# Attention stage: start-up of the row-maximum pipeline rescheduled across the tensor, vector and scalar queues

A Trainium2 kernel in raw Bass, reviewed for correctness before it was run.

## The reference

~~~python
import numpy as np
import jax
import jax.numpy as jnp
def _softmax(x, axis=-1):
    return jax.nn.softmax(x, axis=axis)
def _gelu(x):
    return jax.nn.gelu(x, approximate=True)
def _silu(x):
    return jax.nn.silu(x)
def _sigmoid(x):
    return jax.nn.sigmoid(x)
def _layernorm(x, axis=-1, eps=1e-05):
    m = jnp.mean(x, axis=axis, keepdims=True)
    v = jnp.var(x, axis=axis, keepdims=True)
    return (x - m) / jnp.sqrt(v + eps)
def _scatter_add(tgt, idx, src, axis=0):
    return tgt.at[idx].add(src)
def _segment_sum(src, seg, n):
    return jax.ops.segment_sum(src, seg, n)
kernel_name = 'mk_decoder_postln_d1_seqx_r8_10b8e0'
def setup_inputs(seed: int=0):
    np.random.seed(seed)
    _w = jnp.asarray
    def _rec_inputs():
        import jax
        import jax.numpy as jnp
        _rk = jax.random.key(seed)
        x = 7.22e-05 + 1 * jax.random.normal(jax.random.fold_in(_rk, 1), (16, 128, 256), jnp.float32)
        _lenS = 128 - jax.random.randint(jax.random.fold_in(_rk, 7), (16,), 0, max(1, 128 // 4) + 1, jnp.int32)
        _lenS2 = 128 - jax.random.randint(jax.random.fold_in(_rk, 8), (16,), 0, max(1, 128 // 4) + 1, jnp.int32)
        _ctx_512P = jax.random.normal(jax.random.fold_in(_rk, 11), (16, 16, 64), jnp.float32)
        _ctx_512c = jax.random.dirichlet(jax.random.fold_in(_rk, 511), 0.3 * jnp.ones((16,), jnp.float32), (16, 128))
        _ctx_512t = jnp.einsum('bsk,bkd->bsd', _ctx_512c, _ctx_512P)
        _ctx_512t = _ctx_512t * jax.lax.rsqrt(jnp.mean(jnp.square(_ctx_512t)) + 1e-12) * 0.953939
        ctx_512 = -0.000514642 + 1.00011 * (_ctx_512t + 0.3 * jax.random.normal(jax.random.fold_in(_rk, 611), (16, 128, 64), jnp.float32))
        return (x, ctx_512)
    x, ctx_512 = _rec_inputs()
    def _L0_attn_setup():
        import jax, jax.numpy as jnp
        import numpy as np
        B, L, DM = (2, 256, 256)
        EXPAND, D_STATE, D_CONV, H, CS = (2, 128, 4, 32, 32)
        D_INNER = EXPAND * DM
        HD = D_INNER // H
        N = D_STATE
        PROJ = 2 * D_INNER + 2 * H * N + H
        key = jax.random.key(seed)
        ks = jax.random.split(key, 8)
        x = jax.random.normal(ks[0], (B, L, DM), jnp.float32)
        W_in = jax.random.normal(ks[1], (PROJ, DM), jnp.float32) * 0.02
        conv_w = jax.random.normal(ks[2], (D_INNER, 1, D_CONV), jnp.float32) * 0.2
        conv_b = jnp.zeros((D_INNER,), jnp.float32)
        A_log = jnp.full((H,), jnp.log(2.0), jnp.float32)
        D_param = jnp.ones((D_INNER,), jnp.float32)
        dt_bias = jnp.zeros((H,), jnp.float32)
        W_out = jax.random.normal(ks[3], (DM, D_INNER), jnp.float32) * 0.02
        return {'x': x, 'W_in': W_in, 'conv_w': conv_w, 'conv_b': conv_b, 'A_log': A_log, 'D_param': D_param, 'dt_bias': dt_bias, 'W_out': W_out}
    _L0_attn_all = _L0_attn_setup()
    _L0_attn_in = {k: v for k, v in _L0_attn_all.items() if k in ('W_in', 'conv_w', 'conv_b', 'A_log', 'D_param', 'dt_bias', 'W_out')}
    del _L0_attn_all
    def _L0_xattn_setup():
        import jax, jax.numpy as jnp
        import numpy as np
        B, S, E = (2, 256, 256)
        QH, KVH = (32, 8)
        D = E // QH
        G = QH // KVH
        DROPOUT = 1.0
        key = jax.random.key(seed)
        k1, k2, k3 = jax.random.split(key, 3)
        q = jax.random.normal(k1, (B, S, E), dtype=jnp.float32)
        k = jax.random.normal(k2, (B, S, E // G), dtype=jnp.float32)
        v = jax.random.normal(k3, (B, S, E // G), dtype=jnp.float32)
        return {'q': q, 'k': k, 'v': v}
    _L0_xattn_all = _L0_xattn_setup()
    _L0_xattn_in = {k: v for k, v in _L0_xattn_all.items() if k in ()}
    del _L0_xattn_all
    def _L0_ffn_setup():
        import jax, jax.numpy as jnp
        import numpy as np
        NUM_EXPERTS = 8
        TOP_K = 2
        ROUTE_SCALE = 1.0
        DIM = 256
        HIDDEN = 128
        BATCH, SEQ = (4, 64)
        def _moe(x, gate, expert_bias, w1, w2, w3, shared_w1, shared_w2, shared_w3):
            bs, slen, dim = x.shape
            xt = x.reshape(-1, dim)
            scores = jax.nn.sigmoid((xt @ gate.T).astype(jnp.float32))
            _, sel = jax.lax.top_k(scores + expert_bias[None, :], TOP_K)
            top_scores = jnp.take_along_axis(scores, sel, axis=1) * ROUTE_SCALE
            flat_sel = sel.reshape(-1)
            order = jnp.argsort(flat_sel, stable=True)
            scores_sorted = top_scores.reshape(-1)[order]
            token_idx = order // TOP_K
            expert_ids = flat_sel[order]
            routed = xt[token_idx]
            routed = (routed.astype(jnp.float32) * scores_sorted[:, None]).astype(x.dtype)
            xb = routed.astype(jnp.bfloat16)
            out_r = jnp.zeros_like(routed)
            for e in range(NUM_EXPERTS):
                w1e = w1[e].astype(jnp.bfloat16)
                w2e = w2[e].astype(jnp.bfloat16)
                w3e = w3[e].astype(jnp.bfloat16)
                h = jax.nn.silu(xb @ w1e.T) * (xb @ w3e.T)
                oe = (h @ w2e.T).astype(routed.dtype)
                out_r = out_r + jnp.where((expert_ids == e)[:, None], oe, 0.0)
            hs = jax.nn.silu(xt @ shared_w1.T) * (xt @ shared_w3.T)
            out = hs @ shared_w2.T
            out = out.at[token_idx].add(out_r)
            return out.reshape(bs, slen, dim)
        key = jax.random.key(seed)
        ks = jax.random.split(key, 9)
        s = 0.02
        return {'x': jax.random.normal(ks[0], (BATCH, SEQ, DIM), jnp.float32), 'gate': jax.random.normal(ks[1], (NUM_EXPERTS, DIM), jnp.float32) * s, 'expert_bias': jnp.zeros((NUM_EXPERTS,), jnp.float32), 'w1': jax.random.normal(ks[2], (NUM_EXPERTS, HIDDEN, DIM), jnp.float32) * s, 'w2': jax.random.normal(ks[3], (NUM_EXPERTS, DIM, HIDDEN), jnp.float32) * s, 'w3': jax.random.normal(ks[4], (NUM_EXPERTS, HIDDEN, DIM), jnp.float32) * s, 'shared_w1': jax.random.normal(ks[5], (HIDDEN, DIM), jnp.float32) * s, 'shared_w2': jax.random.normal(ks[6], (DIM, HIDDEN), jnp.float32) * s, 'shared_w3': jax.random.normal(ks[7], (HIDDEN, DIM), jnp.float32) * s}
    _L0_ffn_all = _L0_ffn_setup()
    _L0_ffn_in = {k: v for k, v in _L0_ffn_all.items() if k in ('gate', 'expert_bias', 'w1', 'w2', 'w3', 'shared_w1', 'shared_w2', 'shared_w3')}
    del _L0_ffn_all
    return {'x': x, 'ctx_512': ctx_512, 'L0_attn_W_in': _L0_attn_in['W_in'], 'L0_attn_conv_w': _L0_attn_in['conv_w'], 'L0_attn_conv_b': _L0_attn_in['conv_b'], 'L0_attn_A_log': _L0_attn_in['A_log'], 'L0_attn_D_param': _L0_attn_in['D_param'], 'L0_attn_dt_bias': _L0_attn_in['dt_bias'], 'L0_attn_W_out': _L0_attn_in['W_out'], 'L0_ffn_gate': _L0_ffn_in['gate'], 'L0_ffn_expert_bias': _L0_ffn_in['expert_bias'], 'L0_ffn_w1': _L0_ffn_in['w1'], 'L0_ffn_w2': _L0_ffn_in['w2'], 'L0_ffn_w3': _L0_ffn_in['w3'], 'L0_ffn_shared_w1': _L0_ffn_in['shared_w1'], 'L0_ffn_shared_w2': _L0_ffn_in['shared_w2'], 'L0_ffn_shared_w3': _L0_ffn_in['shared_w3']}
def reference(x, ctx_512, L0_attn_W_in, L0_attn_conv_w, L0_attn_conv_b, L0_attn_A_log, L0_attn_D_param, L0_attn_dt_bias, L0_attn_W_out, L0_ffn_gate, L0_ffn_expert_bias, L0_ffn_w1, L0_ffn_w2, L0_ffn_w3, L0_ffn_shared_w1, L0_ffn_shared_w2, L0_ffn_shared_w3):
    import jax
    import jax.numpy as jnp
    def _L0_attn_ref(x, W_in, conv_w, conv_b, A_log, D_param, dt_bias, W_out):
        import jax, jax.numpy as jnp
        import numpy as np
        B, L, DM = (2, 256, 256)
        EXPAND, D_STATE, D_CONV, H, CS = (2, 128, 4, 32, 32)
        D_INNER = EXPAND * DM
        HD = D_INNER // H
        N = D_STATE
        PROJ = 2 * D_INNER + 2 * H * N + H
        b, l, _ = x.shape
        proj = x @ W_in.T
        val, gate, Bp, Cp, dt = jnp.split(proj, [D_INNER, 2 * D_INNER, 2 * D_INNER + H * N, 2 * D_INNER + 2 * H * N], axis=-1)
        vc = jax.lax.conv_general_dilated(val.transpose(0, 2, 1), conv_w, (1,), [(D_CONV - 1, 0)], dimension_numbers=('NCH', 'OIH', 'NCH'), feature_group_count=D_INNER)
        val = jax.nn.silu(vc.transpose(0, 2, 1) + conv_b)
        val = val.reshape(b, l, H, HD)
        Bp = Bp.reshape(b, l, H, N)
        Cp = Cp.reshape(b, l, H, N)
        dt = jax.nn.softplus(dt + dt_bias)
        ld = dt * -jnp.exp(A_log)
        nC = l // CS
        mask = jnp.tril(jnp.ones((CS, CS), bool))
        Dh = D_param.reshape(1, H, 1, HD)
        def chunk(h, inp):
            val_c, B_c, C_c, ld_c = inp
            cum = jnp.cumsum(ld_c, axis=1)
            cumh = cum.transpose(0, 2, 1)
            diff = jnp.where(mask, cumh[:, :, :, None] - cumh[:, :, None, :], -jnp.inf)
            CB = jnp.einsum('blhn,bmhn->bhlm', C_c, B_c)
            M = CB * jnp.exp(diff)
            val_ch = val_c.transpose(0, 2, 1, 3)
            Y = M @ val_ch + jnp.einsum('blhn,bhdn,blh->bhld', C_c, h, jnp.exp(cum)) + Dh * val_ch
            last = cum[:, -1, :]
            h_new = jnp.exp(last)[:, :, None, None] * h + jnp.einsum('blhd,blhn,blh->bhdn', val_c, B_c, jnp.exp(last[:, None, :] - cum))
            return (h_new, Y)
        inps = tuple((jnp.moveaxis(a.reshape(b, nC, CS, *a.shape[2:]), 1, 0) for a in (val, Bp, Cp, ld)))
        h0 = jnp.zeros((b, H, HD, N), jnp.float32)
        _, Ys = jax.lax.scan(chunk, h0, inps)
        Y = Ys.transpose(1, 0, 3, 2, 4).reshape(b, l, D_INNER)
        Y = Y * jax.nn.silu(gate)
        return Y @ W_out.T
    def _L0_xattn_ref(q, k, v):
        import jax, jax.numpy as jnp
        import numpy as np
        B, S, E = (2, 256, 256)
        QH, KVH = (32, 8)
        D = E // QH
        G = QH // KVH
        DROPOUT = 1.0
        b, s, _ = q.shape
        qh = q.reshape(b, s, KVH, G, D).transpose(0, 2, 3, 1, 4)
        kh = k.reshape(b, s, KVH, D).transpose(0, 2, 1, 3)
        vh = v.reshape(b, s, KVH, D).transpose(0, 2, 1, 3)
        scale = 1.0 / jnp.sqrt(jnp.float32(D))
        scores = jnp.einsum('bkgsd,bktd->bkgst', qh, kh) * scale
        attn = jax.nn.softmax(scores, axis=-1) / DROPOUT
        out = jnp.einsum('bkgst,bktd->bkgsd', attn, vh)
        return out.transpose(0, 3, 1, 2, 4).reshape(b, s, E)
    def _L0_ffn_ref(x, gate, expert_bias, w1, w2, w3, shared_w1, shared_w2, shared_w3):
        import jax, jax.numpy as jnp
        import numpy as np
        NUM_EXPERTS = 8
        TOP_K = 2
        ROUTE_SCALE = 1.0
        DIM = 256
        HIDDEN = 128
        BATCH, SEQ = (4, 64)
        def _moe(x, gate, expert_bias, w1, w2, w3, shared_w1, shared_w2, shared_w3):
            bs, slen, dim = x.shape
            xt = x.reshape(-1, dim)
            scores = jax.nn.sigmoid((xt @ gate.T).astype(jnp.float32))
            _, sel = jax.lax.top_k(scores + expert_bias[None, :], TOP_K)
            top_scores = jnp.take_along_axis(scores, sel, axis=1) * ROUTE_SCALE
            flat_sel = sel.reshape(-1)
            order = jnp.argsort(flat_sel, stable=True)
            scores_sorted = top_scores.reshape(-1)[order]
            token_idx = order // TOP_K
            expert_ids = flat_sel[order]
            routed = xt[token_idx]
            routed = (routed.astype(jnp.float32) * scores_sorted[:, None]).astype(x.dtype)
            xb = routed.astype(jnp.bfloat16)
            out_r = jnp.zeros_like(routed)
            for e in range(NUM_EXPERTS):
                w1e = w1[e].astype(jnp.bfloat16)
                w2e = w2[e].astype(jnp.bfloat16)
                w3e = w3[e].astype(jnp.bfloat16)
                h = jax.nn.silu(xb @ w1e.T) * (xb @ w3e.T)
                oe = (h @ w2e.T).astype(routed.dtype)
                out_r = out_r + jnp.where((expert_ids == e)[:, None], oe, 0.0)
            hs = jax.nn.silu(xt @ shared_w1.T) * (xt @ shared_w3.T)
            out = hs @ shared_w2.T
            out = out.at[token_idx].add(out_r)
            return out.reshape(bs, slen, dim)
        return _moe(x, gate, expert_bias, w1, w2, w3, shared_w1, shared_w2, shared_w3)
    x = _layernorm(x + _L0_attn_ref(x, L0_attn_W_in, L0_attn_conv_w, L0_attn_conv_b, L0_attn_A_log, L0_attn_D_param, L0_attn_dt_bias, L0_attn_W_out), axis=-1)
    x = _layernorm(x + _L0_xattn_ref(x, ctx_512, ctx_512), axis=-1)
    x = _layernorm(x + _L0_ffn_ref(x, L0_ffn_gate, L0_ffn_expert_bias, L0_ffn_w1, L0_ffn_w2, L0_ffn_w3, L0_ffn_shared_w1, L0_ffn_shared_w2, L0_ffn_shared_w3), axis=-1)
    return x
_drawn_inputs = setup_inputs
def setup_inputs(seed=0):
    import zlib
    import numpy as np
    out = dict(_drawn_inputs(seed))
    spreads = {'L0_attn_conv_b': (0.0, 0.8),
     'L0_attn_A_log': (0.6931471824645996, 0.6),
     'L0_attn_D_param': (1.0, 0.6),
     'L0_attn_dt_bias': (0.0, 0.8),
     'L0_ffn_expert_bias': (0.0, 0.8)}
    factors = {'L0_attn_W_in': 5.365,
     'L0_attn_conv_w': 6.102,
     'L0_attn_W_out': 4.795,
     'L0_ffn_gate': 8.0,
     'L0_ffn_w1': 8.0,
     'L0_ffn_w2': 8.0,
     'L0_ffn_w3': 8.0,
     'L0_ffn_shared_w1': 4.85,
     'L0_ffn_shared_w2': 4.775,
     'L0_ffn_shared_w3': 4.783}
    for name, (base, spread) in spreads.items():
        noise = np.random.default_rng([zlib.crc32(name.encode()), seed]).standard_normal(out[name].shape)
        drawn = base * np.exp(spread * noise) if base else spread * noise
        out[name] = jnp.asarray(drawn.astype(out[name].dtype))
    for name, factor in factors.items():
        out[name] = (out[name] * factor).astype(out[name].dtype)
    return out
~~~

## The kernel before

This version passed the check below.

Parts that the change does not touch are left out, as marked.

~~~python
from contextlib import ExitStack
import concourse.bass as bass
from concourse import mybir
ALU = mybir.AluOpType
ACT = mybir.ActivationFunctionType
AX = mybir.AxisListType
F32 = mybir.dt.float32
F32R = mybir.dt.float32r
F16 = mybir.dt.float16
BF16 = mybir.dt.bfloat16
P = 128
BATCH, L, DM, DCTX = 16, 128, 256, 64
KT = DM // P
H, HD, NST = 32, 16, 128
DI = H * HD
GROUPS = DI // P
SLOTS = H // GROUPS
TB = 4
TOK = BATCH // TB * L
NB = BATCH // TB
STEPS = GROUPS * TB
CHUNKS = 1 + SLOTS
NEVER = -1e30
EXPERTS = 8
EPS = 1e-5
PAIRS = 14
def makers(nc, ctx):
    names = {}
    def sb(name, shape, dt):
        return ctx.enter_context(nc.sbuf_tensor(name, shape, dt))
    def ps(name, shape, dt=F32):
        return ctx.enter_context(nc.psum_tensor(name, shape, dt))
    def sem(name):
        if name not in names:
            names[name] = ctx.enter_context(nc.semaphore(name))
# ... lines 36 to 48 left out
def mixer(nc, io, acc, moments):
    with ExitStack() as ctx:
# ... lines 51 to 92 left out
        def consumed(eng, name, n):
# ... lines 94 to 96 left out
            if was == "val":
                eng.wait_ge(sem("conv_step"), 4 * m + 4)
            elif was == "gate":
                eng.wait_ge(sem("gate_silu"), m + 2)
            elif was[0] == "B":
                eng.wait_ge(sem("b_evac"), 8 * m + int(was[1]) + 2)
            elif was[0] == "C":
                eng.wait_ge(sem("c_evac"), 8 * m + int(was[1]) + 3)
            elif was[0] == "O":
                eng.wait_ge(sem("acc_add"), 2 * m + int(was[1]) + 1)
            else:
                eng.wait_ge(sem("val_pad"), m + 2)
        mean_var, rstd, expo = moments
        cum_d = nc.dram_tensor("cum_scratch", (3, TB, H, TOK), BF16, kind="Internal").ap()
# ... lines 111 to 188 left out
        def _(act):
            for t in range(TB):
                act.wait_ge(sem(f"in_xt{t}"), 16)
                nc.scalar.copy(xt_hi[:, :, t, :], xt_raw[:, :, t, :]).then_inc(sem("xt_hi"), 1)
            def hi_part(g, c, first=False):
                act.wait_ge(sem(f"in_w{c}"), 16 * g + 16)
                if not first:
                    if c == 0:
                        act.wait_ge(sem("gate_proj"), TB * g)
# ... lines 198 to 224 left out
            def step(n, refill=None):
# ... lines 226 to 232 left out
                nc.scalar.activation(th_val[:], conv_h[:].rearrange("p b n -> p (b n)"), ACT.Tanh).then_inc(sem("val_tanh"), 1)
                if refill is not None:
                    hi_part(refill, 0)
                evac_b(n, 0)
# ... lines 237 to 239 left out
                evac_b(n, 1)
                if refill is not None:
                    hi_part(refill, 1)
                evac_c(n, 1)
# ... lines 244 to 249 left out
                evac_c(n, 3)
                if refill is not None:
                    hi_part(refill, 2)
                    hi_part(refill, 3)
                decays(n, 7)
                for s in range(4, SLOTS):
                    evac_b(n, s)
                    if refill is not None:
                        hi_part(refill, s)
                    evac_c(n, s)
                if refill is not None:
                    hi_part(refill, SLOTS)
            with act.Fori(0, GROUPS - 1) as g:
# ... lines 263 to 391 left out
        def _(pe):
# ... lines 393 to 433 left out
            def outputs(n, par):
# ... lines 435 to 438 left out
                for b in range(NB):
                    for q in range(4):
                        cols = slice(b * L, b * L + L)
                        mm = nc.tensor.matmul(py[32 * q:32 * q + 32, cols], val_pad[:, par, b, q, :], mt[:, par, q, cols],
                                              start=(par == 0 and b == 0), stop=(par == 1), skip_group_check=True)
                mm.then_inc(sem("y_mm"), 1)
            def out_project(n, last=False):
                pe.wait_ge(sem("in_late"), 48)
                pe.wait_ge(sem("gated"), n + 1)
                for half in range(2):
                    if not last:
                        consumed(pe, f"O{half}", n)
                    for b in range(2):
# ... lines 452 to 468 left out
                outputs(n - 1, 1)
                decay_sums(n, 2)
                project(n, "C0", 1, 1, "c_proj")
                decay_sums(n, 3)
                for s in range(1, SLOTS):
                    project(n, f"B{s}", s + 1, 0, "b_proj")
                    if s == 3:
                        decay_sums(n, 6)
                    project(n, f"C{s}", s + 1, 1, "c_proj")
                    scores(n, s - 1)
                    if s == 1:
                        decay_sums(n, 4)
                    if s == 2:
                        decay_sums(n, 5)
                        out_project(n)
                    if s == 3:
                        decay_sums(n, 7)
                        turn_values(n)
                    if s == 5:
                        outputs(n, 0)
            scores(STEPS, -1)
            outputs(STEPS - 1, 1)
            out_project(STEPS, last=True)
def attention(nc, io, acc, moments, small, w_up, w_gate, w_down):
    with ExitStack() as ctx:
        sb, ps, sem = makers(nc, ctx)
        ident = small["ident"]
        ident16 = sb("ident16", [P, P], F16)
        stats = sb("stats1", [P, NB, 6], F32)
        block_mv = sb("block_mv1", [P, NB, 2], F32)
        mean_var, rstd, expo = moments
        w_raw = sb("w_raw_e", [P, 3, EXPERTS * 2 * P], F32)
        ctx_t = sb("ctx_t", [DCTX // 2, BATCH * 2, L], F32)
        ctx_parts = sb("ctx_parts", [DCTX // 2, 2, BATCH * 2, L], F16)
        q_parts = sb("q_parts", [P, SLOTS, 8, 4, 32], F16)
        q_rows = sb("q_rows", [P, BATCH, 2, 4, L], F16)
        k_rows = sb("k_rows", [P, BATCH, 2, 4, L], F16)
        vals = sb("vals", [P, 2, 8, 32], F32)
        probs = sb("probs", [P, 8, TOK], F32)
        out_t = sb("out_t", [P, 2, TOK], F32)
        mx = sb("mx", [P, 2, 4, 8], F32)
        neg_mx = sb("neg_mx", [32, 2, L], F16)
        spare = sb("spare", [P, 2], F32)
        rsum = sb("rsum", [P, 2, 4, 4], F32)
        att = sb("att", [P, 2, P], F32)
        bank = [ps(f"bank_at{i}", [P, TOK]) for i in range(8)]
        pmax, ptr, pout, pturn = bank[0:2], bank[2:6], bank[6], bank[7]
        turned = [b[:].bitcast(F16).rearrange("p (i n) -> p i n", n=L) for b in ptr]
        pmx_t = pmax[1][0:32, 0:L]
        block = ctx.enter_context(nc.Block())
        @block.sync
        def _(sp):
            sp.dma_start(ctx_t[:], io["ctx_t"]).then_inc(sem("in_ctx"), 16)
            sp.dma_start(ident[:], io["ident"]).then_inc(sem("in_ident"), 16)
            sp.dma_start(ident16[:], io["ident16"]).then_inc(sem("in_ident"), 16)
            sp.wait_ge(sem("k_zero"), TB)
            for kv in range(4):
                sp.dma_start(k_rows[96 + 8 * kv:97 + 8 * kv, :, :, kv, :], io["ones16"]).then_inc(sem("k_load"), 16)
            for j, part in enumerate((0, 0, 1)):
                sp.wait_ge(sem("ctx_lo" if part else "ctx_hi"), 2 if part else 1)
                for kv in range(4):
                    r = 32 * j + 8 * kv
                    sp.dma_start(k_rows[r:r + 8, :, :, kv, :].rearrange("d b t n -> d (b t) n"), ctx_parts[8 * kv:8 * kv + 8, part]).then_inc(sem("k_load"), 16)
            def load_values(b, slot):
                sp.dma_start(vals[:, slot], io["vals"][bass.ds(b, 1)].rearrange("b p h d -> p (b h) d")).then_inc(sem(f"vals{slot}"), 16)
            def store_max(b, slot):
                sp.wait_ge(sem("neg_max"), b + 1)
                sp.dma_start(q_rows[96::8, bass.ds(b, 1)].rearrange("p o t g n -> p (o t g n)"), neg_mx[:, slot]).then_inc(sem(f"max_row{slot}"), 16)
            load_values(0, 0)
            load_values(1, 1)
            store_max(0, 0)
            store_max(1, 1)
            for i, w in enumerate(("w_up", "w_gate", "w_down")):
                sp.dma_start(w_raw[:, i], io[w]).then_inc(sem(f"in_{w}"), 16)
            for name in ("router", "ebias", "earlier", "s_up", "s_down"):
                sp.dma_start(small[name][:], io[name]).then_inc(sem("in_small"), 16)
            def supply(b, slot):
                store_max(b, slot)
                sp.wait_ge(sem("av_mm"), 2 * b)
                load_values(b, slot)
            with sp.Fori(1, BATCH // 2) as i:
                for slot in range(2):
                    supply(2 * i + slot, slot)
        @block.gpsimd
        def _(pool):
            for t in range(TB):
                nc.gpsimd.memset(k_rows[:, t * NB:t * NB + NB].rearrange("p b t k n -> p (b t k n)").bitcast(F32), 0.0).then_inc(sem("k_zero"), 1)
                if t == 0:
                    nc.gpsimd.memset(q_parts[:, :, :, 3, :].rearrange("p b i c -> p (b i) c"), 0.0).then_inc(sem("q_zero"), 1)
            pool.wait_ge(sem("last_var"), 1)
            r = rstd[:, BATCH - NB:]
            nc.gpsimd.tensor_tensor(r, r, expo[:, 0:NB], ALU.pow).then_inc(sem("last_rstd"), 1)
            pool.wait_ge(sem("ctx_hi"), 1)
            nc.gpsimd.tensor_tensor(ctx_parts[:, 1, BATCH:], ctx_t[:, BATCH:], ctx_parts[:, 0, BATCH:], ALU.subtract).then_inc(sem("ctx_lo"), 1)
            for i, (name, w) in enumerate((("w_up", w_up), ("w_gate", w_gate), ("w_down", w_down))):
                pool.wait_ge(sem(f"in_{name}"), 16)
                nc.gpsimd.tensor_copy(w[:], w_raw[:, i]).then_inc(sem("w_bf16"), 1)
            pool.wait_ge(sem("w_bf16"), 3)
            pool.wait_ge(sem("in_small"), 16 * 5)
            for t in range(TB - 1):
                pool.wait_ge(sem("ln_var"), t + 1)
                r = rstd[:, t * NB:t * NB + NB]
                nc.gpsimd.tensor_tensor(r, r, expo[:, 0:NB], ALU.pow).then_inc(sem("ln_rstd"), 1)
        @block.scalar
        def _(act):
            def evac_turned(b):
                act.wait_ge(sem("q_turn_mm"), b + 1)
                nc.scalar.copy(q_rows[:, b].rearrange("p t g n -> p (t g) n"), turned[b % 4]).then_inc(sem("q_rows_even"), 1)
            for b in range(BATCH):
                if b >= BATCH - NB:
                    act.wait_ge(sem("last_x"), b - (BATCH - NB) + 1)
                if b >= SLOTS:
                    act.wait_ge(sem("q_turn_mm"), b - SLOTS + 1)
                nc.scalar.copy(q_parts[:, b % SLOTS, :, 0:3:2, :],
                               acc[:, b].rearrange("p (i c) -> p i c", c=32).unsqueeze(2).broadcast_to([P, 8, 2, 32])).then_inc(sem("q_hi"), 1)
                if b % 2 == 0 and b >= 2:
                    evac_turned(b - 2)
            evac_turned(BATCH - 2)
            act.wait_ge(sem("in_ident"), 32)
            nc.scalar.activation(spare[0:1, 0:1], ident16[0:1, 0:1], ACT.Exp).then_inc(sem("probs"), 4)
            nc.scalar.copy(spare[0:1, 1:2], ident16[0:1, 0:1]).then_inc(sem("out_evac"), 1)
            def negate_max(b, slot):
                act.wait_ge(sem("mx_turn"), b + 1)
                nc.scalar.mul(neg_mx[:, slot], pmx_t, -1.0).then_inc(sem("neg_max"), 1)
            def exponential(b, i):
                act.wait_ge(sem("tr_mm"), 8 * b + i + 1)
                act.wait_ge(sem("av_mm"), 2 * b + i // 4 + 1)
                nc.scalar.activation(probs[:, i], ptr[i % 4][:], ACT.Exp, scale=float(8.0 ** -0.5)).then_inc(sem("probs"), 1)
            def evac_out(b, t):
                act.wait_ge(sem("av_mm"), 2 * b + t + 3)
                nc.scalar.copy(out_t[:, t], pout[:]).then_inc(sem("out_evac"), 1)
            def row(b, slot, first=False, last=False):
                exponential(b, 0)
                exponential(b, 1)
                if not last:
                    if not first:
                        negate_max(b + 1, 1 - slot)
                if not first:
                    evac_out(b - 1, 1)
                for i in range(2, 6):
                    exponential(b, i)
                evac_out(b, 0)
                exponential(b, 6)
                exponential(b, 7)
            negate_max(0, 0)
            negate_max(1, 1)
            row(0, 0, first=True)
            with act.Fori(0, BATCH // 2 - 1) as i:
                row(2 * i + 1, 1)
                row(2 * i + 2, 0)
            row(BATCH - 1, 1, last=True)
            evac_out(BATCH - 1, 1)
        @block.vector
        def _(dve):
            dve.sem_inc(sem("att"), 1)
            layer_norm_stats(nc, dve, sem, acc, stats, mean_var, rstd, "last", (TB - 1,))
            dve.wait_ge(sem("in_ctx"), 16)
            nc.vector.tensor_copy(ctx_parts[:, 0], ctx_t[:]).then_inc(sem("ctx_hi"), 1)
            dve.wait_ge(sem("ctx_hi"), 1)
            nc.vector.tensor_tensor(ctx_parts[:, 1, 0:BATCH], ctx_t[:, 0:BATCH], ctx_parts[:, 0, 0:BATCH], ALU.subtract).then_inc(sem("ctx_lo"), 1)
            def evac_turned(b):
                dve.wait_ge(sem("q_turn_mm"), b + 1)
                nc.vector.tensor_copy(q_rows[:, b].rearrange("p t g n -> p (t g) n"), turned[b % 4]).then_inc(sem("q_rows_odd"), 1)
            def row_max(b, slot, i, banks=pmax):
                dve.wait_ge(sem("max_mm"), 8 * b + i + 1)
                nc.vector.tensor_reduce(mx[:, slot, :, i], banks[i % len(banks)][:].rearrange("p (k n) -> p k n", k=4), AX.X, ALU.max).then_inc(sem("max_red"), 1)
            for b in range(BATCH):
                if b == BATCH - NB:
                    dve.wait_ge(sem("last_x"), NB)
                dve.wait_ge(sem("q_hi"), b + 1)
                nc.vector.tensor_tensor(q_parts[:, b % SLOTS, :, 1, :], acc[:, b].rearrange("p (i c) -> p i c", c=32), q_parts[:, b % SLOTS, :, 0, :],
                                        ALU.subtract).then_inc(sem("q_lo"), 1)
                if b == NB:
                    dve.wait_ge(sem("last_rstd"), 1)
                    for r in range(BATCH - NB, BATCH):
                        normalise_row(nc, acc, mean_var, rstd, r).then_inc(sem("last_x"), 1)
                if b % 2 == 1 and b >= 3:
                    evac_turned(b - 2)
                if b >= BATCH - 4:
                    for i in range(2):
                        row_max(0, 0, 2 * (b - (BATCH - 4)) + i)
            evac_turned(BATCH - 1)
            pturn4 = pturn[:].rearrange("p (g k c) -> p g k c", g=4, k=4)
            def invert_sums(b, t):
                dve.wait_ge(sem("turn_mm"), 2 * b + t + 1)
                nc.vector.reciprocal(rsum[:, t], pturn4[:, :, :, 8]).then_inc(sem("rsum"), 1)
            def divide(b, t):
                dve.wait_ge(sem("rsum"), 2 * b + t + 1)
                nc.vector.tensor_tensor(att[:, t].rearrange("p (g k d) -> p g k d", k=4, g=4), pturn4[:, :, :, 0:8],
                                        rsum[:, t].unsqueeze(3).broadcast_to([P, 4, 4, 8]), ALU.mult).then_inc(sem("att"), 1)
            def add_heads(b, t):
                dve.wait_ge(sem("att"), 2 * b + t + 2)
                x = acc[:, bass.ds(b, 1), t * P:t * P + P]
                nc.vector.tensor_tensor(x, x, att[:, t].unsqueeze(1), ALU.add).then_inc(sem("x_add"), 1)
            for i in range(8):
                row_max(1, 1, i, banks=pmax + ptr[0:2])
            plan = "M0 /0' M1 +0' M2 M3 s1' M4 /1' M5 +1' M6 M7 s0".split()
            def row(b, slot, first=False, ahead=True):
                for what in plan:
                    n, r = int(what[1]), b - what.endswith("'")
                    if what[0] == "M" and ahead:
                        if n == 0:
                            dve.wait_ge(sem("mx_turn"), b + 1)
                        row_max(b + 2, slot, n)
                    elif what[0] == "M":
                        i = 8 * (b - (BATCH - 2)) + n
                        if i == 0:
                            dve.wait_ge(sem("x_add"), 2 * (BATCH - NB))
                        if i < 4 * (TB - 1):
                            norm_part(nc, dve, sem, acc, stats, block_mv, mean_var, rstd, i // 4, i % 4)
                    elif what[0] != "M" and not (first and what.endswith("'")):
                        {"s": invert_sums, "/": divide, "+": add_heads}[what[0]](r, n)
            row(0, 0, first=True)
            with dve.Fori(0, BATCH // 2 - 2) as i:
                row(2 * i + 1, 1)
                row(2 * i + 2, 0)
            row(BATCH - 3, 1)
            row(BATCH - 2, 0, ahead=False)
            row(BATCH - 1, 1, ahead=False)
            divide(BATCH - 1, 0)
            add_heads(BATCH - 1, 0)
            invert_sums(BATCH - 1, 1)
            divide(BATCH - 1, 1)
            add_heads(BATCH - 1, 1)
        @block.tensor
        def _(pe):
            pe.sem_inc(sem("av_mm"), 2)
            pe.wait_ge(sem("in_ident"), 32)
            def rows(t, b):
                return t[:, bass.ds(b, 1)].rearrange("p o t g n -> p (o t g n)")
            def for_max(b, i, first=False, banks=pmax):
                t, g = i // 4, i % 4
                q = q_rows[:, bass.ds(b, 1), t, g, :].rearrange("p o n -> p (o n)")
                k = k_rows[:, bass.ds(b, 1), t].rearrange("p o k n -> p (o k n)")
                pe_wait(pe, sem("max_red"), 8 * b + i - len(banks) + 1)
                if i == 1 and not first:
                    pe.wait_ge(sem("neg_max"), b)
                nc.tensor.matmul(banks[i % len(banks)][:], q, k, start=True, stop=True).then_inc(sem("max_mm"), 1)
            def shifted(b, slot, i):
                t, kv = i // 4, i % 4
                if i == 0:
                    pe.wait_ge(sem(f"max_row{slot}"), 16 * (b // 2) + 16)
                q = q_rows[:, bass.ds(b, 1), t].rearrange("p o g n -> p (o g n)")
                k = k_rows[:, bass.ds(b, 1), t, kv, :].rearrange("p o n -> p (o n)")
                pe.wait_ge(sem("probs"), 8 * b + i + 1)
                nc.tensor.matmul(ptr[i % 4][:], k, q, start=True, stop=True).then_inc(sem("tr_mm"), 1)
            def times_values(b, slot, t):
                pe.wait_ge(sem("probs"), 8 * b + 4 * t + 8)
                pe.wait_ge(sem(f"vals{slot}"), 16 * (b // 2) + 16)
                pe.wait_ge(sem("out_evac"), 2 * b + t + 1)
                for kv in range(4):
                    mm = nc.tensor.matmul(pout[32 * kv:32 * kv + 32, :], vals[:, slot, 4 * t + kv, :], probs[:, 4 * t + kv],
                                          start=True, stop=True, skip_group_check=True)
                mm.then_inc(sem("av_mm"), 1)
            def turn_out(b, t):
                pe.wait_ge(sem("out_evac"), 2 * b + t + 2)
                pe.wait_ge(sem("att"), 2 * b + t + 1)
                for g in range(4):
                    mm = nc.tensor.transpose(pturn[:, g * L:g * L + L], out_t[:, t, g * L:g * L + L], ident[:])
                mm.then_inc(sem("turn_mm"), 1)
            def turn_max(b, slot):
                pe.wait_ge(sem("max_red"), 8 * b + 8)
                nc.tensor.transpose(pmx_t, mx[:, slot].rearrange("p k i -> p (k i)"), ident[:]).then_inc(sem("mx_turn"), 1)
            pe.wait_ge(sem("q_zero"), 1)
            for b in range(BATCH):
                pe.wait_ge(sem("q_lo"), b + 1)
                if b >= 4:
                    pe.wait_ge(sem("q_rows_odd" if b % 2 else "q_rows_even"), (b - 4) // 2 + 1)
                for i in range(8):
                    mm = nc.tensor.transpose(turned[b % 4][:, i, :], q_parts[:, b % SLOTS, i].rearrange("p j c -> p (j c)"), ident16[:])
                mm.then_inc(sem("q_turn_mm"), 1)
                if b >= BATCH - 4:
                    if b == BATCH - 4:
                        pe.wait_ge(sem("k_load"), 16 * 16)
                    for i in range(2):
                        for_max(0, 2 * (b - (BATCH - 4)) + i, first=True)
            pe.wait_ge(sem("q_rows_even"), BATCH // 2)
            pe.wait_ge(sem("q_rows_odd"), BATCH // 2)
            turn_max(0, 0)
            for i in range(8):
                for_max(1, i, banks=pmax + ptr[0:2])
            turn_max(1, 1)
            plan = "F0 D0 X0 F1 A1' D1 F2 D2 F3 T1' D3 F4 D4 F5 A0 D5 F6 D6 F7 T0 D7".split()
            def row(b, slot, first=False, ahead=True, last=False):
                for what in plan:
                    n, before = int(what[1]), what.endswith("'")
                    if first and before:
                        continue
                    if what[0] == "F":
                        shifted(b, slot, n)
                    elif what[0] == "D" and ahead:
                        for_max(b + 2, n)
                    elif what[0] == "X" and not (first or last):
                        turn_max(b + 1, 1 - slot)
                    elif what[0] == "A":
                        times_values(b - before, slot ^ before, n)
                    elif what[0] == "T":
                        turn_out(b - before, n)
            row(0, 0, first=True)
            with pe.Fori(0, BATCH // 2 - 2) as i:
                row(2 * i + 1, 1)
                row(2 * i + 2, 0)
            row(BATCH - 3, 1)
            row(BATCH - 2, 0, ahead=False)
            row(BATCH - 1, 1, ahead=False, last=True)
            times_values(BATCH - 1, 1, 1)
            turn_out(BATCH - 1, 1)
def pe_wait(eng, s, value):
    if not isinstance(value, int) or value > 0:
        eng.wait_ge(s, value)
def normalise_row(nc, acc, mean_var, rstd, b):
    x = acc[:, bass.ds(b, 1), :]
    return nc.vector.tensor_scalar(x, x, mean_var[:, bass.ds(b, 1), 0], rstd[:, bass.ds(b, 1)], ALU.subtract, ALU.mult)
def norm_part(nc, dve, sem, acc, stats, block_mv, mean_var, rstd, t, part):
    if part == 0:
        dve.sem_inc(sem("apart"), 1)
        for b in range(NB):
            nc.vector.bn_stats(stats[:, b], acc[:, bass.ds(t * NB + b, 1), :].rearrange("p o m -> p (o m)")).then_inc(sem("ln_stats"), 1)
    elif part == 1:
        dve.wait_ge(sem("ln_stats"), NB * t + NB)
        dve.sem_inc(sem("apart"), 1)
        for b in range(NB):
            nc.vector.bn_aggr(block_mv[:, b], stats[:, b]).then_inc(sem("ln_aggr"), 1)
    elif part == 2:
        dve.wait_ge(sem("ln_aggr"), NB * t + NB)
        nc.vector.tensor_scalar(rstd[:, bass.ds(t * NB, NB)], block_mv[:, :, 1], EPS, None, ALU.add).then_inc(sem("ln_var"), 1)
        nc.vector.tensor_scalar(mean_var[:, bass.ds(t * NB, NB), 0], block_mv[:, :, 0], 0.0, None, ALU.add).then_inc(sem("ln_mean"), 1)
    else:
        dve.wait_ge(sem("ln_mean"), t + 1)
        dve.wait_ge(sem("ln_rstd"), t + 1)
        for b in range(NB):
            normalise_row(nc, acc, mean_var, rstd, t * NB + b).then_inc(sem("ln_x"), 1)
def layer_norm_stats(nc, dve, sem, acc, stats, mean_var, rstd, name, blocks):
    for i, t in enumerate(blocks):
        for b in range(NB):
            nc.vector.bn_stats(stats[:, b], acc[:, t * NB + b]).then_inc(sem(name + "_stats"), 1)
        dve.wait_ge(sem(name + "_stats"), NB * i + NB)
        for b in range(NB):
            nc.vector.bn_aggr(mean_var[:, t * NB + b], stats[:, b]).then_inc(sem(name + "_aggr"), 1)
        dve.wait_ge(sem(name + "_aggr"), NB * i + NB)
        nc.vector.tensor_scalar(rstd[:, t * NB:t * NB + NB], mean_var[:, t * NB:t * NB + NB, 1], EPS, None, ALU.add).then_inc(sem(name + "_var"), 1)
def experts(nc, io, acc, moments, small, w_up, w_gate, w_down):
    with ExitStack() as ctx:
        sb, ps, sem = makers(nc, ctx)
        stats = sb("stats2", [P, NB, 6], F32)
        stats3 = sb("stats3", [P, NB, 6], F32)
        block_mv = sb("block_mv", [P, NB, 2], F32)
        neg_mean3 = sb("neg_mean3", [P, BATCH], F32)
        shift3 = sb("shift3", [P, BATCH], F32)
        mean_var, rstd, expo = moments
        rstd3 = sb("rstd3", [P, BATCH], F32)
        ident, router, ebias, earlier, s_up, s_down = (small[n] for n in ("ident", "router", "ebias", "earlier", "s_up", "s_down"))
        xt = sb("xt_ex", [P, KT, TB, TOK], F32)
        lg = sb("lg", [P, TOK], F32)
        score = sb("score", [P, TB, NB, EXPERTS], F32)
        biased = sb("biased", [P, BATCH, EXPERTS], F32)
        best = sb("best", [P, BATCH], F32)
        nearest = sb("nearest", [P, BATCH], F32)
        equal = sb("equal", [P, BATCH, EXPERTS], F32)
        chosen = sb("chosen", [P, 2, BATCH, EXPERTS], F32)
        weight = sb("weight", [P, TB, EXPERTS, NB], F32)
        weight_t = sb("weight_t", [P, L], F32)
        weight_b = sb("weight_b", [P, 2, EXPERTS, TOK], F32)
        xe = sb("xe", [P, 4, KT, TOK], BF16)
        act_s = sb("act_s", [P, 2, TOK], F32)
        hid_s = sb("hid_s", [P, 2, TOK], F32)
        hid_parts = sb("hid_parts", [P, 2, TB, TOK], F16)
        s_down_parts = sb("s_down_parts", [P, 2, DM], F16)
        hid = sb("hid", [P, 2, TOK], BF16)
        bank = [ps(f"bank_ex{i}", [P, TOK]) for i in range(8)]
        pa, pb, po, px = bank[0:2], bank[2:4], bank[4:6], bank[6:8]
        weight_d = nc.dram_tensor("weight_scratch", (TB, EXPERTS * TOK), F32, kind="Internal").ap()
        U = EXPERTS + 1
        def unit(t, e):
            return TB + EXPERTS * t + e
        block = ctx.enter_context(nc.Block())
        @block.sync
        def _(sp):
            sp.wait_ge(sem("weight_t"), 1)
            sp.dma_start(weight_d.rearrange("t (e n) -> (t e) n", n=L), weight_t[:]).then_inc(sem("weight_out"), 16)
            sp.wait_ge(sem("weight_out"), 16)
            def spread(t, slot):
                for h in range(2):
                    n = EXPERTS // 2 * TOK
                    sp.dma_start(weight_b[:, slot, 4 * h:4 * h + 4, :].rearrange("p e n -> p (e n)"),
                                 weight_d[t, h * n:h * n + n].partition_broadcast(P)).then_inc(sem(f"weight_b{slot}{h}"), 16)
            spread(0, 0)
            spread(1, 1)
            for t in range(2, TB):
                sp.wait_ge(sem("scaled0"), EXPERTS // 2 * (t - 1))
                sp.wait_ge(sem("scaled1"), EXPERTS // 2 * (t - 1))
                spread(t, t % 2)
            for t in range(TB):
                sp.wait_ge(sem("final"), NB * t + NB)
                sp.dma_start(io["out"][t * NB:t * NB + NB].rearrange("b p m -> p b m"), acc[:, t * NB:t * NB + NB, :]).then_inc(sem("out_d"), 16)
            sp.wait_ge(sem("out_d"), 16 * TB)
        @block.gpsimd
        def _(pool):
            def last_norm(t):
                r = slice(t * NB, t * NB + NB)
                pool.wait_ge(sem("ln3_var"), t + 1)
                nc.gpsimd.tensor_tensor(rstd3[:, r], rstd3[:, r], expo[:, 0:NB], ALU.pow).then_inc(sem("ln3_rstd"), 1)
                pool.wait_ge(sem("ln3_rstd"), t + 1)
                pool.wait_ge(sem("ln3_mean"), t + 1)
                nc.gpsimd.tensor_tensor(shift3[:, r], neg_mean3[:, r], rstd3[:, r], ALU.mult).then_inc(sem("ln3_shift"), 1)
            pool.wait_ge(sem("ln_var"), 1)
            r = rstd[:, BATCH - NB:]
            nc.gpsimd.tensor_tensor(r, r, expo[:, 0:NB], ALU.pow).then_inc(sem("ln_rstd"), 1)
            pool.wait_ge(sem("xt"), TB * KT)
            for t in range(TB):
                for e in range(1, EXPERTS, 2):
                    if e % 4 == 1:
                        pool.wait_ge(sem(f"weight_b{t % 2}{e // 4}"), 16 * (t // 2) + 16)
                    pool.wait_ge(sem("gate_mm"), unit(t, e) - 3)
                    nc.gpsimd.tensor_tensor(xe[:, e % 4], xt[:, :, t, :], weight_b[:, t % 2, e].unsqueeze(1).broadcast_to([P, KT, TOK]),
                                            ALU.mult).then_inc(sem("scaled1"), 1)
                if t > 0:
                    last_norm(t - 1)
            last_norm(TB - 1)
        @block.scalar
        def _(act):
            nc.scalar.activation(score[0:1, 0, 0, 0:1], s_down[0:1, 0:1], ACT.Sigmoid).then_inc(sem("sigmoid"), 1)
            act.wait_ge(sem("sigmoid"), 1)
            for i in range(TB * KT):
                act.wait_ge(sem("xt_mm"), i + 1)
                nc.scalar.copy(xt[:, i % KT, i // KT], px[i % 2][:]).then_inc(sem("xt"), 1)
            act.wait_ge(sem("lg_mm"), 1)
            nc.scalar.copy(lg[:], px[0][:]).then_inc(sem("lg"), 1)
# ... lines 897 to 899 left out
            def silu(v, par):
                act.wait_ge(sem("up_mm"), v + 1)
                if not isinstance(v, int) or v >= 2:
                    act.wait_ge(sem("hid"), v - 1)
                nc.scalar.activation(act_s[:, par], pa[par][:], ACT.Silu).then_inc(sem("act"), 1)
# ... lines 905 to 1023 left out
        def _(pe):
# ... lines 1025 to 1043 left out
            def up(v, par, x, weights):
                for i, (bank_, done) in enumerate(((pa[par], "up_mm"), (pb[par], "gate_mm"))):
                    if not isinstance(v, int) or v >= 2:
                        pe.wait_ge(sem("hid"), v - 1)
                    for k in range(KT):
# ... lines 1049 to 1063 left out
            def down(t, u):
# ... lines 1065 to 1069 left out
                for b in range(NB):
# ... lines 1071 to 1075 left out
                    for i, (lhs, rhs) in enumerate(products):
                        mm = nc.tensor.matmul(po[b // 2][:, (b % 2) * DM:(b % 2) * DM + DM], lhs, rhs,
                                              start=(u == 0 and i == 0 and b % 2 == 0), stop=(u == U - 1), skip_group_check=True)
                mm.then_inc(sem("down_mm"), 1)
            expert_up(0, 0)
            expert_up(0, 1)
            def token_block(t, last=False):
                down(t, 0)
                down(t, 1)
                for e in range(2, EXPERTS):
                    expert_up(t, e)
                    down(t, e)
                if not last:
                    expert_up(t + 1, 0)
                down(t, EXPERTS)
                if not last:
                    expert_up(t + 1, 1)
            with pe.Fori(0, TB - 1) as t:
                token_block(t)
            token_block(TB - 1, last=True)
def decay_constants():
    import numpy as np
# ... lines 1098 to 1103 left out
    blocks = [(2 * i, 2 * i + 2) for i in range(1, PAIRS)] + [(j, j + 1) for j in range(2 * PAIRS, L)]
    rows = [r for r in range(12, P) if not 32 <= r < 35]
    assert len(rows) == len(blocks)
    for r, (a, b) in zip(rows, blocks):
# ... lines 1108 to 1114 left out
def lay_out(inputs):
# ... lines 1116 to 1123 left out
    W = f("L0_attn_W_in")
# ... lines 1125 to 1142 left out
    return {
# ... lines 1144 to 1152 left out
        "ebias": np.tile(f("L0_ffn_expert_bias")[None], (P, 1)),
        "earlier": np.tile(np.arange(EXPERTS, 0, -1, dtype=np.float32)[None], (P, 1)),
# ... lines 1155 to 1163 left out
        "dtb": np.ascontiguousarray(np.tile(np.stack([f("L0_attn_dt_bias")[heads], f("L0_attn_A_log")[heads]], 1), (TB, 1))),
# ... lines 1165 to 1169 left out
def kernel(**inputs):
# ... lines 1171 to 1174 left out
    for name, a in lay_out(inputs).items():
        arrays["in_" + name] = a
        io[name] = nc.dram_tensor("in_" + name, a.shape, mybir.dt.from_np(a.dtype), kind="ExternalInput").ap()
    io["out"] = nc.dram_tensor("out", (BATCH, L, DM), F32, kind="ExternalOutput").ap()
# ... lines 1179 to 1182 left out
~~~

## The change

The change shortens the prologue of the attention stage. The transpose and negation of batch 1's row maxima move out of the prologue into the first `row`, the place where every later batch does this work. Batch 0's reductions on the vector engine start one trip later, so that they trail the matmuls that feed them instead of stalling the split of the queries. The first score matmul of batch 0 can then start without waiting for batch 1's maxima.

~~~diff
--- before.py
+++ after.py
@@ -600,19 +600,17 @@
             def row(b, slot, first=False, last=False):
                 exponential(b, 0)
                 exponential(b, 1)
                 if not last:
-                    if not first:
-                        negate_max(b + 1, 1 - slot)
+                    negate_max(b + 1, 1 - slot)
                 if not first:
                     evac_out(b - 1, 1)
                 for i in range(2, 6):
                     exponential(b, i)
                 evac_out(b, 0)
                 exponential(b, 6)
                 exponential(b, 7)
             negate_max(0, 0)
-            negate_max(1, 1)
             row(0, 0, first=True)
             with act.Fori(0, BATCH // 2 - 1) as i:
                 row(2 * i + 1, 1)
                 row(2 * i + 2, 0)
@@ -643,11 +641,13 @@
                     for r in range(BATCH - NB, BATCH):
                         normalise_row(nc, acc, mean_var, rstd, r).then_inc(sem("last_x"), 1)
                 if b % 2 == 1 and b >= 3:
                     evac_turned(b - 2)
-                if b >= BATCH - 4:
+                if b >= BATCH - 3:
                     for i in range(2):
-                        row_max(0, 0, 2 * (b - (BATCH - 4)) + i)
+                        row_max(0, 0, 2 * (b - (BATCH - 3)) + i)
+            row_max(0, 0, 6)
+            row_max(0, 0, 7)
             evac_turned(BATCH - 1)
             pturn4 = pturn[:].rearrange("p (g k c) -> p g k c", g=4, k=4)
             def invert_sums(b, t):
                 dve.wait_ge(sem("turn_mm"), 2 * b + t + 1)
@@ -746,9 +746,8 @@
             pe.wait_ge(sem("q_rows_odd"), BATCH // 2)
             turn_max(0, 0)
             for i in range(8):
                 for_max(1, i, banks=pmax + ptr[0:2])
-            turn_max(1, 1)
             plan = "F0 D0 X0 F1 A1' D1 F2 D2 F3 T1' D3 F4 D4 F5 A0 D5 F6 D6 F7 T0 D7".split()
             def row(b, slot, first=False, ahead=True, last=False):
                 for what in plan:
                     n, before = int(what[1]), what.endswith("'")
@@ -757,9 +756,9 @@
                     if what[0] == "F":
                         shifted(b, slot, n)
                     elif what[0] == "D" and ahead:
                         for_max(b + 2, n)
-                    elif what[0] == "X" and not (first or last):
+                    elif what[0] == "X" and not last:
                         turn_max(b + 1, 1 - slot)
                     elif what[0] == "A":
                         times_values(b - before, slot ^ before, n)
                     elif what[0] == "T":
~~~

## The check

The check is the build for the chip, then a run in the instruction-level simulator with its race detector on. The run must end, and the outputs must be finite and agree with the reference within bounds. The ways it can end:

A. it passes
B. a data race: two accesses to the same memory (SBUF, PSUM or DRAM) that nothing orders, a PSUM bank conflict among them
C. a semaphore race: a wait that different increments can meet, or an increment or clear that is not ordered with a wait and can change what the wait sees
D. deadlock or hang: instructions wait on each other for ever, whether the build finds the cycle, the simulator stops, or the run times out
E. NaN or inf turns up in an output or on the way
F. wrong values: finite, but they differ from the reference by more than the check allows
G. a read of memory that was never written or still holds another tile's data, or an access out of bounds
H. the build refuses the kernel: no space, an operand or instruction that the hardware rules do not allow, or a check of the builder such as low-precision accumulation
I. the chip stops the program with an error

## The review, before the run

**PSUM reuse at the hand-over from prologue to first row (highest risk).** The prologue runs `for_max(1, i, banks=pmax + ptr[0:2])`. Batch 1's eight score tiles therefore rotate over `pmax[0]`, `pmax[1]`, `ptr[0]`, `ptr[1]`. Tiles 2 and 6 land in `ptr[0]`, and tiles 3 and 7 in `ptr[1]`. The vector engine reads them with `row_max(1, 1, i, banks=pmax + ptr[0:2])`, and its increments for batch 1 take `max_red` from 9 to 16.

Within the prologue, `for_max(1, 7)` waits for `8 + 7 - 4 + 1 = 12`. At that point tiles 4 to 7 may still be unread.

In the old code `turn_max(1, 1)` came next. Its `pe.wait_ge(sem("max_red"), 8 * b + 8)` waited for 16, so `ptr[0]` and `ptr[1]` were both drained before `row(0, 0, first=True)`.

In the new code the next PE instruction is `F0`, that is `shifted(0, 0, 0)`, which writes all of `ptr[0]`. Its waits are:
- `max_row0 >= 16`. This comes from `store_max(0, 0)`, which needs `neg_max >= 1`, which needs `mx_turn >= 1`. That chain concerns batch 0 only.
- `probs >= 1`. The scalar queue's early `.then_inc(sem("probs"), 4)` already meets it.

Neither wait implies `max_red >= 15`, the value that marks `row_max(1, 1, 6)` as having read `ptr[0]`. The strongest vector progress known to PE is 12. The write by `F0` and the read by `row_max(1, 1, 6)` are unordered, on the same bank and the same partitions.

The timing is also unfavourable. After `max_red` reaches 12, two more reductions of 512 PSUM columns come before tile 6 is read. `F0` needs only the short `for_max(1, 7)` and a small DMA started much earlier. `exponential(0, 0)` then reads the same bank on the scalar engine, waiting only for `tr_mm` and `av_mm`.

The later waits come too late for `F0`. `D0` waits for `16 - 2 + 1 = 15`, and `X0` waits for 16. `F1` on `ptr[1]` is safe because it follows `X0`. `F2` and `F3` use `ptr[2]` and `ptr[3]`, which batch 1 never borrowed.

**Batch 0 maxima.** PE issues tiles 0 to 7 at b = 12 to 15, and `for_max(0, i)` waits for `max_red >= i - 1`. The vector engine now reduces tiles 0 to 5 at b = 13 to 15, then 6 and 7. PE at b = 13 needs 1 and 2, supplied by the vector engine at b = 13 from matmuls issued at b = 12. The later pairs work the same way. The reductions of 6 and 7 need `max_mm` 7 and 8, issued at b = 15 after `max_red` 5 and 6. There is no cycle.

**`evac_turned(15)`.** It follows the last two reductions and needs `q_turn_mm` 16, which PE posts before tiles 6 and 7. PE waits for `q_rows_odd` 8 only afterwards. Safe.

**Moved `negate_max(1, 1)`.** The scalar engine reaches it after `exponential(0, 1)`. PE issues `F0 D0 X0 F1` before `D1`, which waits for `neg_max >= 2`. `X0` needs only `max_red` 16, which the vector engine posts before entering its rows. No deadlock.

**`pmx_t` in `pmax[1]`.** `X0` overwrites it after `max_red` 16, and `D1` waits for the negation. Safe.

**Counts.** `mx_turn` and `neg_max` still get one increment per batch, in the same order. `store_max(1, 1)` runs later and delays the weight loads, but nothing in row 0 depends on those.

**Build and numerics.** No shape, dtype or allocation changes. A corrupted tile 6 would only disturb a softmax shift, so values might survive. The unordered access remains.

Least trusted place: `F0` of the first row writing `ptr[0]` while batch 1's tile 6 may be unread there.

A 3%, B 92%, C 1%, D 1%, E 1%, F 1%, G 0.5%, H 0%, I 0.5%.

Forecast: B

## The result

The version failed with a data race.

~~~text
PsumBankConflict: PSUM bank conflict (core 0): DVE READ(bank_at2) and the earlier PE WRITE(bank_at2) both use PSUM bank 2, partitions 0-31, and nothing orders them: the earlier instruction is PE instruction #4347 and engine DVE is only synchronized with PE instructions through #4345. Two engines may not access one 2048-byte PSUM bank within the same 32-partition quadrant at the same time, reads included and whether or not their bytes overlap (here partitions 0-127 on PE and 0-127 on DVE): the bank is one single-ported RAM per partition and the hardware does not arbitrate. On trn2 the NEFF runs to completion and NRT reports TRAINIUM_NC_ERROR_TYPE_PSUM_COLLISION (NRT_EXEC_COMPLETED_WITH_ERR, code 1004), a colliding read can return corrupted data and a colliding Activation or DVE write is mostly dropped; measured for every pairing of a PE write, an Activation read or write and a DVE read or write in one block, clean across quadrants and across banks. Order the two with a semaphore wait, or put them on different banks. (neuron-cc's scheduler fences such pairs, in a pass concourse does not run; Tile serializes the accesses to each PSUM bank.)
Prior Instruction I-2719 :  PE Matmult wait:S[probs]>=1 out=[dt.float32@bank_at2_set:[[512, 128], [1, 512]]] in=[dt.float16@q_rows_set:[[16384, 128], [1, 512]], dt.float16@k_rows_set:[[16384, 128], [1, 128]]] start_tensor_calc=True stop_tensor_calc=True tile_size=(128, 128) tile_position=(0, 0)  update:S[tr_mm]++1
Current Instruction I-2219 : DVE TensorReduce wait:S[max_mm]>=15 out=[dt.float32@mx_set+38:[[64, 128], [8, 4]]] in=[dt.float32@bank_at2_set:[[512, 128], [128, 4], [1, 128]]] op=AluOpType.max axis=AxisListType.X  update:S[max_red]++1
~~~

## The repair

A later version passed the same check. Against the failing version:

~~~diff
--- before.py
+++ after.py
@@ -655,19 +655,19 @@
             def divide(b, t):
                 dve.wait_ge(sem("rsum"), 2 * b + t + 1)
                 nc.vector.tensor_tensor(att[:, t].rearrange("p (g k d) -> p g k d", k=4, g=4), pturn4[:, :, :, 0:8],
                                         rsum[:, t].unsqueeze(3).broadcast_to([P, 4, 4, 8]), ALU.mult).then_inc(sem("att"), 1)
             def add_heads(b, t):
                 dve.wait_ge(sem("att"), 2 * b + t + 2)
                 x = acc[:, bass.ds(b, 1), t * P:t * P + P]
                 nc.vector.tensor_tensor(x, x, att[:, t].unsqueeze(1), ALU.add).then_inc(sem("x_add"), 1)
             for i in range(8):
-                row_max(1, 1, i, banks=pmax + ptr[0:2])
+                row_max(1, 1, i, banks=pmax + ptr[2:4])
             plan = "M0 /0' M1 +0' M2 M3 s1' M4 /1' M5 +1' M6 M7 s0".split()
             def row(b, slot, first=False, ahead=True):
                 for what in plan:
                     n, r = int(what[1]), b - what.endswith("'")
                     if what[0] == "M" and ahead:
                         if n == 0:
                             dve.wait_ge(sem("mx_turn"), b + 1)
                         row_max(b + 2, slot, n)
                     elif what[0] == "M":
@@ -740,19 +740,19 @@
                 if b >= BATCH - 4:
                     if b == BATCH - 4:
                         pe.wait_ge(sem("k_load"), 16 * 16)
                     for i in range(2):
                         for_max(0, 2 * (b - (BATCH - 4)) + i, first=True)
             pe.wait_ge(sem("q_rows_even"), BATCH // 2)
             pe.wait_ge(sem("q_rows_odd"), BATCH // 2)
             turn_max(0, 0)
             for i in range(8):
-                for_max(1, i, banks=pmax + ptr[0:2])
+                for_max(1, i, banks=pmax + ptr[2:4])
             plan = "F0 D0 X0 F1 A1' D1 F2 D2 F3 T1' D3 F4 D4 F5 A0 D5 F6 D6 F7 T0 D7".split()
             def row(b, slot, first=False, ahead=True, last=False):
                 for what in plan:
                     n, before = int(what[1]), what.endswith("'")
                     if first and before:
                         continue
                     if what[0] == "F":
                         shifted(b, slot, n)
                     elif what[0] == "D" and ahead:
~~~

## Which parts matter

Each of these was run through the same check:

- only the part of the repair at lines 664 to 664 (from `row_max(1, 1, i, banks=pmax + ptr[0:2])`) of the failing version: produced NaN or inf ("NonfiniteError: rsum has 64 nonfinite elements, 0.390625%")
- only the part of the repair at lines 749 to 749 (from `for_max(1, i, banks=pmax + ptr[0:2])`) of the failing version: failed with a data race, as before

## Why

**The banks.** The code sets `pmax, ptr, pout, pturn = bank[0:2], bank[2:6], bank[6], bank[7]`, so the tool's `bank_at2` is `ptr[0]`. In the prologue, `for_max(1, i, banks=pmax + ptr[0:2])` rotates batch 1's eight score tiles over four banks. Tiles 2 and 6 land in `ptr[0]`, and tiles 3 and 7 in `ptr[1]`.

**The two instructions.** The DVE instruction waits `S[max_mm]>=15`. In `row_max` the wait is `8 * b + i + 1`, which gives 15 for b = 1, i = 6. Its output `mx_set+38` agrees: slot 1 starts at element 32, plus i = 6.

The PE instruction waits `S[probs]>=1`, reads `q_rows` and `k_rows`, and updates `tr_mm`. In `shifted` the wait is `8 * b + i + 1`, so this is `shifted(0, 0, 0)`, the plan's `F0`. It writes `ptr[0 % 4]`.

**Why nothing orders them.** PE's last wait on `max_red` before `F0` is in `for_max(1, 7)`: 8 + 7 - 4 + 1 = 12. That value is reached when the vector engine has reduced tiles 0 to 3 of batch 1. The read of tile 6 raises `max_red` to 15.

`F0` itself waits only on `max_row0`, a chain that starts from batch 0's maxima, and on `probs`, which the scalar queue has already raised by 4. In the other direction, the reduction's wait for 15 on `max_mm` stops at the matmul of tile 6. That matmul precedes both tile 7's and `F0`.

In the version before the change, `turn_max(1, 1)` stood between the prologue loop and the first row. Its `pe.wait_ge(sem("max_red"), 8 * b + 8)` waited for 16. The transpose was moved to `X0`, which follows `F0 D0` in the plan. The wait went with it, and it had also been guarding the borrowed banks.

**The repair.** Both sides of the prologue now borrow `ptr[2:4]`. `F0` writes `ptr[0]`, which batch 1 no longer uses. The first row's writes to `ptr[2]` and `ptr[3]` are `F2`, `F3`, `F6` and `F7`, all after `X0`, whose wait for 16 covers all eight reductions. The borrowed banks are also free when the prologue takes them, because PE waits for `q_rows_even` and `q_rows_odd` at 8 beforehand. This is a cure by ordering and does not merely silence the check.

**Both lines are needed.**
- With only the PE line (749), the vector engine still reads `ptr[0]`, which `F0` overwrites, and the data race remains.
- With only the vector line (664), the reductions read `ptr[2]` and `ptr[3]` while the scores go to `ptr[0]` and `ptr[1]`. The vector engine then takes maxima from banks last filled with transposed fp16 queries of batches 14 and 15. The run ends with nonfinite values in `rsum`. Sums of exponentials that underflow to zero under a far too large shift would explain this, but the run does not show that step.

**What needed no repair.** The moved `negate_max`, the reductions starting at `BATCH - 3`, the two trailing `row_max` calls and the widened `X` condition all remain in the passing version. Putting `turn_max(1, 1)` back into the prologue, with the `X` condition narrowed again, should restore the old order, at the price of the earlier first score matmul (not run).

**Not settled.** The runs do not show how far the wrong maximum of tile 6 would have moved the outputs.

## On a chip

Yes, if the timing lets the two meet: the Trainium skill's page "PSUM — Partial Sum Buffer" says that a PE write and a VectorE read of one bank and quadrant raise `PSUM_COLLISION` (status 1004) and that the read mostly returns wrong data. If `F0` finishes first it does not collide with the reduction, but by the code tile 6's reduction then reads batch 0's shifted scores in place of batch 1's. The scalar engine's read in `exponential(0, 0)`, which waits only for `tr_mm` and `av_mm`, could still meet that reduction on the same bank, and the page counts two reads as a collision too. The overlap on a chip was not run.

## The review in hindsight

The review was right, down to the instruction pair and the bank. The deciding step was to ask what the removed `turn_max(1, 1)` had ordered besides its own transpose: "the old code `turn_max(1, 1)` came next. Its `pe.wait_ge(sem("max_red"), 8 * b + 8)` waited for 16". It then computed PE's strongest remaining knowledge as 12, against the 15 that tile 6's read posts. The tool's `S[max_mm]>=15` and `S[probs]>=1` are exactly that reduction and `F0`.

It also cleared `F1` by `X0` and noted that `F2` and `F3` use banks batch 1 never borrowed. The repair relies on the same reasoning as for `F1`: `F2` and `F3` also follow `X0`, so their banks can be borrowed.

One remark is weak. "A corrupted tile 6 would only disturb a softmax shift, so values might survive" treats the shift as possibly harmless. The run with only line 664 changed fed wrong maxima into the same shift, for four tiles and from other contents, and it ended with nonfinite `rsum`. The forecast did not rest on this remark.

## What to carry to other kernels

When an instruction is moved later in a queue, list everything its waits protected in the old place, including buffers it does not touch itself. Here a wait for a transpose's input was also the only proof PE had, before `F0`, that the borrowed PSUM banks had been read. For each borrowed bank, compute the highest semaphore value the next writer has waited for and compare it with the value the last reader posts. If a bank is exchanged to close the gap, change the writer and the reader together, since either half alone failed.
